# A change to a kernel

A Trainium2 kernel in raw Bass. Each change is traced through the code before it is run; then its result is given, and at the end why.

## The inputs

From the reference program:

~~~python
kernel_name = 'mk_gnn_preln_d2_gnn_r32_2545f6'
~~~

The reference program's inputs, by name, type and shape:

~~~text
x: float32 [3125, 64]
src: int32 [103125]
dst: int32 [103125]
edge_weight: float32 [103125]
node_vec: float32 [3125]
L0_gnn_w11: float32 [64, 64]
L0_gnn_b11: float32 [64]
L0_gnn_w12: float32 [64, 64]
L0_gnn_b12: float32 [64]
L0_gnn_w21: float32 [64, 128]
L0_gnn_b21: float32 [128]
L0_gnn_w22: float32 [128, 64]
L0_gnn_b22: float32 [64]
L0_gnn_w31: float32 [64, 64]
L0_gnn_b31: float32 [64]
L0_gnn_w32: float32 [64, 64]
L0_gnn_b32: float32 [64]
L1_gnn_init_w: float32 [64, 128]
L1_gnn_init_b: float32 [128]
L1_gnn_te_w1: float32 [128, 128]
L1_gnn_te_b1: float32 [128]
L1_gnn_te_w2: float32 [128, 128]
L1_gnn_te_b2: float32 [128]
L1_gnn_gat_w0: float32 [128, 256]
L1_gnn_att_src0: float32 [8, 32]
L1_gnn_att_dst0: float32 [8, 32]
L1_gnn_gat_b0: float32 [256]
L1_gnn_adj_w0: float32 [128, 256]
L1_gnn_adj_b0: float32 [256]
L1_gnn_bn_g0: float32 [256]
L1_gnn_bn_b0: float32 [256]
L1_gnn_gat_w1: float32 [256, 256]
L1_gnn_att_src1: float32 [8, 32]
L1_gnn_att_dst1: float32 [8, 32]
L1_gnn_gat_b1: float32 [256]
L1_gnn_adj_w1: float32 [256, 256]
L1_gnn_adj_b1: float32 [256]
L1_gnn_bn_g1: float32 [256]
L1_gnn_bn_b1: float32 [256]
L1_gnn_gat_w2: float32 [256, 128]
L1_gnn_att_src2: float32 [8, 16]
L1_gnn_att_dst2: float32 [8, 16]
L1_gnn_gat_b2: float32 [128]
L1_gnn_adj_w2: float32 [256, 128]
L1_gnn_adj_b2: float32 [128]
L1_gnn_bn_g2: float32 [128]
L1_gnn_bn_b2: float32 [128]
L1_gnn_out_w: float32 [128, 64]
L1_gnn_out_b: float32 [64]
~~~

## The kernel

This version passes the check below. Parts that the changes do not touch are left out, as marked.

~~~python
import itertools
from contextlib import ExitStack
import numpy as np
import concourse.bass as bass
from concourse import mybir
F32, I32, BF16 = mybir.dt.float32, mybir.dt.int32, mybir.dt.bfloat16
ALU, ACT, AX = mybir.AluOpType, mybir.ActivationFunctionType, mybir.AxisListType
R_MAX = bass.bass_isa.ReduceOp.max
P = 128
N = 3125
E = 103125
D = 64
LD = 128
HEADS = 8
TILES = -(-N // P)
T = TILES + 1
NP = T * P
LAST = N - (TILES - 1) * P
PAD = NP
BLOCK = 64
EP = -(-E // (P * 2)) * P * 2
EC = EP // P
BLOCKS = EP // BLOCK
SLOTS = 4
PER_BLOCK = BLOCK // SLOTS
DVE_TILES = T // 2
SORT_TILES = EP // P
RING = 6
TILE_AT = SLOTS
CHUNK = TILE_AT + 1
LISTED = 3
LISTS = RING // LISTED
CHUNKS = E // SLOTS + T + PER_BLOCK * T + RING
LN_EPS = BN_EPS = 1e-5
LRELU_SLOPE = 0.2
NEG = -1.0e30
HALF = LD // 2
PAIR = 2
STEPS = T // PAIR
SILU_STEPS = ((0, 2), (2, 6), (6, STEPS))
PAIRS = T // PAIR
WIDE = PAIR * P
GROUP_DST = 16
GROUPS = P // GROUP_DST
PART_RING = 2
PART_AT = 64
PART_W = GROUP_DST * PAIR * T
WEIGHT_PARTS = 3
AGG_AFTER = {1: (0, 7), 2: (7, 14), 3: (14, 20), 4: (20, T)}
TURN_AT, MID_AFTER, OUT_AFTER = 4, 5, 6
MASK_AT, NEXT_AT = 2, 6
PAIR_ORDER = {1: [12, 11, *range(0, 11)], 2: [9, 10, *range(0, 9), 11, 12]}
LISTED_AT = {i: range(*(t * T // 10 for t in (i - 3, i - 2))) for i in range(3, PAIRS)}
PAIR_HOME = {1: [i % 2 for i in range(PAIRS)], 2: [(i + 1) % 2 for i in range(PAIRS)]}
LAG = 2
STRIP = 512
STRIPS = [(n, min(STRIP, NP - n)) for n in range(0, NP, STRIP)]
GIN_MID = (64, 128, 64)
GAT_IN = (LD, 2 * LD, 2 * LD)
GAT_OUT = (2 * LD, 2 * LD, LD)
TWO_PI = 2.0 * np.pi
PI_HI = 6.28125
PI_MID = float(np.float32(np.round((TWO_PI - PI_HI) * 2.0**20) / 2.0**20))
PI_LO = float(np.float32(TWO_PI - PI_HI - PI_MID))
ROUND = 12582912.0
class Chain:
    def __init__(self, eng, sem):
        self.eng, self.sem, self.n = eng, sem, 0
    def __call__(self, ins):
        self.n += 1
        ins.then_inc(self.sem, 1)
        self.eng.wait_ge(self.sem, self.n)
    def mark(self, ins):
        self.n += 1
        ins.then_inc(self.sem, 1)
        return self.n
    def wait(self, n):
        self.eng.wait_ge(self.sem, n)
    def reset(self):
        if self.n:
            self.eng.sem_inc(self.sem, -self.n)
        self.n = 0
def take(eng, sem, n=1):
    eng.wait_ge(sem, n)
    eng.sem_inc(sem, -n)
def program(nc, a, out, debug):
    x_d, src_d, dst_d, w_d, nv_d, freq_d = (a[k] for k in ("x", "src", "dst", "edge_weight", "node_vec", "freqs"))
    def dram(name, shape, dt=F32):
        return nc.dram_tensor(name, shape, dt, kind="ExternalOutput" if name in debug else "Internal").ap()
# ... lines 90 to 101 left out
    with ExitStack() as ctx:
        def sb(name, shape, dt=F32):
            return ctx.enter_context(nc.sbuf_tensor(name, shape, dt))
        def sem(name):
            return ctx.enter_context(nc.semaphore(name))
# ... lines 107 to 178 left out
        chunks_f, start_f, zero_t = (sb(n, [P, T]) for n in ("chunks_f", "start_f", "zero_t"))
# ... lines 180 to 188 left out
        ell = [ell_list[u // LISTED][:, u % LISTED * CHUNK:(u % LISTED + 1) * CHUNK] for u in range(RING)]
        rows_all = sb("rows_all", [P, RING * SLOTS * max(gat_row)])
        rows = [rows_all[:, u * SLOTS * max(gat_row):(u + 1) * SLOTS * max(gat_row)] for u in range(RING)]
# ... lines 192 to 214 left out
        agg_sb, gin_mid = sb("agg_sb", [2 * D, WIDE]), sb("gin_mid", [P, WIDE])
        arg, turn = af[:, 0:NP], af[:, NP:2 * NP]
        emb_in, emb_mid, emb = turn, arg, turn
        x0_t = x_t[:, 0, :]
        h_t = rf[0:D, 0:NP]
        score = sb("score", [P, SLOTS, HEADS])
        lrel, ex_in = sb("lrel", [P, SLOTS + 1, HEADS]), sb("ex_in", [P, SLOTS + 1, HEADS])
        x_st = [sb(f"x_st{u}", [P, 2 * PAIR * P]) for u in range(2)]
        row_st = [sb(f"row_st{u}", [P, PAIR, max(gat_row) + HEADS]) for u in range(2)]
        row_node = [sb(f"row_node{u}", [P, PAIR], I32) for u in range(2)]
        bn_parts = sb("bn_parts", [P, 2, STEPS])
        bn_sum, bn_sq, mean, var, rstd, rtmp, scale, shift = (
            sb(n, [P, 2]) for n in ("bn_sum", "bn_sq", "mean", "var", "rstd", "rtmp", "scale", "shift"))
        ln_a, ln_b, ln_c, ln_d = (sb(n, [P, T]) for n in ("ln_a", "ln_b", "ln_c", "ln_d"))
        banks = ctx.enter_context(nc.psum_tensor("banks", [P, 8, 512], F32))
# ... lines 230 to 232 left out
        src_ps, w_ps = banks[:, 4, 0:P], banks[:, 4, P:2 * P]
        agg_ps = [banks[:, 5 + u, 0:WIDE] for u in range(2)]
        gin_mid_ps = banks[:, 7, 0:WIDE]
        gin_out_ps = banks[:, 7, WIDE:WIDE + PAIR * D].rearrange("p (j f) -> p j f", f=D)
        A_ps = [[banks[:, 4 * u + b, :] for b in range(PAIR)] for u in range(2)]
        T_ps = [banks[:, 2 + u, :] for u in range(2)]
        exp_ps = [banks[:, (0, 1, 7)[u % 3], u // 3 * 64:u // 3 * 64 + (SLOTS + 1) * HEADS].rearrange("p (r h) -> p r h", h=HEADS) for u in range(RING)]
        shrink = [exp_ps[u][:, SLOTS, :] for u in range(RING)]
        twin_ps = banks[:, 7, 0:P]
        dst_landed, tops_landed, edges_landed, vec_landed, weights_landed = (
            sem(n) for n in ("dst_landed", "tops_landed", "edges_landed", "vec_landed", "weights_landed"))
        iota_done, ident_done, ones_done, pads_ready = (sem(n) for n in ("iota_done", "ident_done", "ones_done", "pads_ready"))
        tops_ready, tops_spread, sw_ready, sw_stored = (sem(n) for n in ("tops_ready", "tops_spread", "sw_ready", "sw_stored"))
        dst_copied, count_zeroed, order_in, order_made = (sem(n) for n in ("dst_copied", "count_zeroed", "order_in", "order_made"))
# ... lines 247 to 263 left out
        ticks = {e: sem(f"ticks_{e}") for e in ("dve", "pool", "act")}
        ell_landed = [sem(f"ell_landed{n}") for n in range(LISTS)]
        ell_wrapped = sem("ell_wrapped")
        rows_free = sem("rows_free")
        rows_landed = [sem(f"rows_landed{u}") for u in range(RING)]
        tile_known = sem("tile_known")
# ... lines 270 to 296 left out
        sqrt_in, sqrt_done, exp_in, exp_done = (sem(n) for n in ("sqrt_in", "sqrt_done", "exp_in", "exp_done"))
# ... lines 298 to 300 left out
        PREP_STORES = [[len(range((PAIR * u + b) or 2 * PAIR, T, 2 * PAIR)) * 16 for b in range(PAIR)] for u in range(2)]
        LOOP_STORES = [len(range(u, STEPS, 2)) * 16 for u in range(2)]
        GROUP = 16 * SLOTS
        block = ctx.enter_context(nc.Block())
        def in_steps(eng, body):
            with eng.Fori(0, STEPS // 2) as it:
                for u in range(2):
                    body(it * 2 + u, u, it)
            body(STEPS - 1, 0, STEPS // 2)
        def plane(ap):
            return ap.rearrange("p a f -> p (a f)")
        @block.sync
        def _(sp):
            by_part = dst_d.rearrange("(p e) -> p e", p=P)
            sp.dma_start(dst_all, by_part).then_inc(dst_landed, 16)
            sp.dma_start(dst_next[0:P - 1, :], by_part[1:P, 0:1], allow_slow_non_contiguous=True).then_inc(dst_landed, 16)
            def load_tops(dst):
                sp.dma_start(tops_i, dst.rearrange("(a b k) -> a b k", a=1, k=BLOCK)[:, :, 0], allow_slow_non_contiguous=True)\
                    .then_inc(tops_landed, 16)
# ... lines 320 to 334 left out
            def sort_loads():
                with sp.Fori(0, sort_tiles) as it:
                    take(sp, sort_free)
                    at = bass.ds(it * P, P)
                    one = lambda v: v[at].rearrange("(p a) -> p a", a=1)
                    sp.dma_start(edge_dst[:, :], one(dst_d)).then_inc(edge_landed, 16)
                    sp.dma_start(edge_src[:, :], one(src_d)).then_inc(edge_landed, 16)
                    sp.dma_start(edge_sw[:, 1:2], one(w_d)).then_inc(edge_landed, 16)
# ... lines 343 to 371 left out
            def store_adj(k, u):
                take(sp, adj_made)
                sp.dma_start(adj_d[bass.ds(k, 1), :, :].rearrange("k p n -> (k p) n"), adj[u]).then_inc(adj_stored[u], 16)
            with sp.Fori(0, PAIRS // 2) as it:
                for u in range(2):
# ... lines 377 to 380 left out
            for l in (1, 2):
                for i, k in enumerate(PAIR_ORDER[l]):
# ... lines 383 to 389 left out
                    if l == 2 and i == 4:
                        sp.wait_ge(recs_landed, 16)
                        sp.dma_start(vec_d.rearrange("(t p) -> p t", p=P), recs[:, :, 3], allow_slow_non_contiguous=True).then_inc(vec_stored, 16)
                    if l == 2 and i == 6:
                        sp.wait_ge(vec_stored, 16)
# ... lines 395 to 398 left out
        def _(pool):
            g = nc.gpsimd
            chain = Chain(pool, pool_chain)
            def gather(dst, table, idx):
                return g.indirect_dma_start(out=dst, out_offset=None, in_=table,
                                            in_offset=bass.IndirectOffsetOnAxis(ap=idx, axis=0))
            def scatter(table, idx, data):
                return g.indirect_dma_start(out=table, out_offset=bass.IndirectOffsetOnAxis(ap=idx, axis=0),
                                            in_=data, in_offset=None)
            def add(table, idx, data):
                return g.indirect_dma_start(out=table, out_offset=bass.IndirectOffsetOnAxis(ap=idx, axis=0),
                                            in_=data, in_offset=None, compute_op=ALU.add)
# ... lines 411 to 424 left out
            def sort_scatters(turns_before, placing):
                with pool.Fori(0, sort_tiles) as it:
# ... lines 427 to 430 left out
                    if placing:
                        scatter(sw_d, place_i[:, 0:1], edge_sw[:, :]).then_inc(placed, 16)
                        scatter(sdst_d.rearrange("(e a) -> e a", a=1), place_i[:, 0:1], edge_dst[:, :]).then_inc(placed, 16)
                        pool.wait_ge(placed, (it + 1) * 32)
                    pool.wait_ge(counted, (it + turns_before + 1) * 16)
                    pool.sem_inc(ticks["pool"], 1)
                    pool.sem_inc(sort_free, 1)
# ... lines 438 to 445 left out
            def fetch_edges(u, got):
                take(pool, edge_pick_ready)
                for j in range(PAIR):
                    gather(edges[u][:, j, :, :].rearrange("p s c -> p (s c)"), sw_d, edge_pick[u][:, j:j + 1]).then_inc(got, 16)
# ... lines 450 to 454 left out
            def fetch_pair(u):
                fetch_edges(1 - u, edges_got)
                with pool.If(more > 0):
                    with pool.Fori(0, more):
                        fetch_edges(2, more_got)
# ... lines 460 to 474 left out
            def pick_blocks():
                take(pool, pick_ready)
                gather(pair[:, :], sw_d, pick_i[:, 0:1]).then_inc(pair_gathered, 16)
            pick_blocks()
            with pool.Fori(0, T) as t:
# ... lines 480 to 482 left out
                with pool.Fori(0, blocks) as s:
                    pick_blocks()
                    take(pool, ell_ready)
                    row = nc.s_assert_within(start + s * PER_BLOCK, 0, CHUNKS - PER_BLOCK,
                                             skip_runtime_bounds_check_because="CHUNKS has room for every tile's last block")
                    g.dma_start(ell_d[:, bass.ds(row, PER_BLOCK), :], ell_new[:, :, :]).then_inc(ell_stored, 16)
                    pool.wait_ge(ell_stored, (block_start + s) * 16 + 16)
                    pool.sem_inc(ticks["pool"], 1)
                    pool.sem_inc(ell_free_new, 1)
            pool.sem_inc(ell_done, 1)
            rounds = pool.value_load(meta[0:1, 0:1], min_val=1, max_val=CHUNKS // RING)
            pool.wait_ge(pads_stored, 3 * 16)
            def chunk_gathers(layer, table, width):
                with pool.Fori(0, rounds) as it:
                    for u in range(RING):
                        if u % LISTED == 0:
                            take(pool, ell_landed[u // LISTED], 16)
                            pool.sem_inc(tile_known, 1)
                        take(pool, rows_free)
                        for r in range(SLOTS):
                            gather(rows[u][:, r * width:(r + 1) * width], table, ell[u][:, r:r + 1])\
                                .then_inc(rows_landed[u], 16)
            def store_rows(table, width):
                def store(step, u, turn):
                    for b in range(PAIR):
                        take(pool, row_ready)
                        scatter(table, row_node[u][:, b:b + 1], row_st[u][:, b, 0:width]).then_inc(row_stored[u][b], 16)
                in_steps(pool, store)
            def rows_all_stored(loops):
                for u in range(2):
                    for b in range(PAIR):
                        pool.wait_ge(row_stored[u][b], PREP_STORES[u][b] + LOOP_STORES[u] * loops)
            pool.wait_ge(x1_stored, 16)
            for t in range(T):
                gather(x_res[:, t, :], x1_d, node_i[:, t:t + 1]).then_inc(x_gathered, 16)
            for l in range(3):
                store_rows(gat_tab[l], gat_row[l])
                rows_all_stored(1 + l)
                chunk_gathers(l, gat_tab[l], gat_row[l])
            for t in range(TILES):
                take(pool, fin_ready)
                n = P if t < TILES - 1 else LAST
# ... lines 525 to 527 left out
        def _(act):
# ... lines 529 to 536 left out
            def load(dst, src):
                act.dma_start(dst, src).then_inc(weights_landed, 16)
# ... lines 539 to 564 left out
            def sqrt(n, wide):
                take(act, sqrt_in)
                s.activation(rtmp[:, 0:wide] if n else ln_c[:, :], var[:, 0:wide] if n else ln_b[:, :],
                             ACT.Sqrt).then_inc(sqrt_done, 1)
            sqrt(0, 0)
            def keep_part(u, c):
                n = c % PART_RING
                take(act, part_made[n])
                act.sem_inc(hot_free[n], 1)
                s.activation(adj_cells[u][:, :, :, c * GROUP_DST:(c + 1) * GROUP_DST], part_cells[n], ACT.Copy).then_inc(part_free[n], 1)
            def keep_agg(u):
                take(act, agg_made)
                s.activation(agg_sb[:, :], agg_ps[u], ACT.Copy).then_inc(agg_copied, 1)
            def keep_mid(l):
                m = GIN_MID[l]
                take(act, mid_made[0])
                s.activation(gin_mid[0:m, :], gin_mid_ps[0:m, :], ACT.Relu, bias=b1[l][:, 0:1]).then_inc(mid_copied[0], 1)
            def keep_pair(u, first=False):
                for c in range(GROUPS):
                    if c == 0:
                        take(act, adj_stored[u], 16)
                    keep_part(u, c)
                    if c == max(AGG_AFTER) and not first:
                        keep_agg(1 - u)
                    if c == MID_AFTER and not first:
                        keep_mid(0)
# ... lines 591 to 613 left out
            def keep_emb(i):
                n, width = STRIPS[i]
                take(act, B_made[i % 2])
                s.activation(emb[:, n:n + width], banks[:, 2 + i % 2, 0:width], ACT.Identity, bias=te_b2[:, 0:1]).then_inc(B_free[i % 2], 1)
            for i, (n, width) in enumerate(STRIPS):
                take(act, mid_made[i % 2])
                s.activation(emb_mid[:, n:n + width], banks[:, i % 2, 0:width], ACT.Silu, bias=te_b1[:, 0:1]).then_inc(mid_copied[i % 2], 1)
                if i:
                    keep_emb(i - 1)
            keep_emb(i)
            sqrt(0, 0)
            for i, (n, width) in enumerate(STRIPS):
                take(act, ht_made)
                s.activation(h_t[:, n:n + width], banks[0:D, i % 2, 0:width], ACT.Copy).then_inc(ht_copied, 1)
            def load_list(n, at):
                act.dma_start(ell_list[n][:, :], ell_d[:, at + n * LISTED:at + (n + 1) * LISTED, :].rearrange("p k c -> p (k c)") if isinstance(at, int)
                              else ell_d[:, bass.ds(at + n * LISTED, LISTED), :].rearrange("p k c -> p (k c)")).then_inc(ell_landed[n], 16)
            take(act, ell_done)
            rounds = act.value_load(meta[0:1, 0:1], min_val=1, max_val=CHUNKS // RING)
            for n in range(LISTS):
                load_list(n, 0)
            act.dma_start(ell_d[:, bass.ds(rounds * RING, RING), :], ell_d[:, 0:RING, :]).then_inc(ell_wrapped, 16)
            strip = 0
            for l in range(3):
                width, c = gat_row[l], head[l]
                def keep_rows(step, u, turn):
                    take(act, A_made)
                    for b in range(PAIR):
                        act.wait_ge(row_stored[u][b], turn * 16 + (LOOP_STORES[u] * l + PREP_STORES[u][b]))
                        act.sem_inc(ticks["act"], 1)
                        s.activation(row_st[u][:, b, 0:width + HEADS], A_ps[u][b][:, 0:width + HEADS], ACT.Copy).then_inc(row_made, 1)
                        s.activation(row_node[u][:, b:b + 1], recs[:, bass.ds(step * PAIR + b, 1), 2], ACT.Copy).then_inc(row_ready, 1)
                in_steps(act, keep_rows)
                for f in range(kout[l]):
                    for n, w in STRIPS:
                        u = strip % 2
                        take(act, res_made[u])
                        s.activation(y_t[:, f, n:n + w], T_ps[u][:, 0:w], ACT.Identity, bias=gat_b[l][:, f:f + 1]).then_inc(res_copied[u], 1)
                        strip += 1
                s.activation(shrink[RING - 1], zero_t[:, 0:HEADS], ACT.Exp)
                act.wait_ge(ell_wrapped, 16)
                with act.Fori(0, rounds) as it:
                    for u in range(RING):
                        take(act, exp_in)
                        s.activation(exp_ps[u], ex_in[:, :, :], ACT.Exp).then_inc(rows_free, 1)
                        s.activation(rows[u][:, 0:SLOTS * width].rearrange("p (r h q) -> p r h q", h=HEADS, q=c + 1)[:, :, :, c],
                                     ex_in[:, 0:SLOTS, :], ACT.Exp).then_inc(exp_done, 1)
                        if u % LISTED == LISTED - 1:
                            load_list(u // LISTED, (it + 1) * RING)
                def keep_means(step, u, turn):
                    take(act, xT_made)
                    for f in range(kout[l]):
                        made, col = T_ps[u][:, f * PAIR * P:(f + 1) * PAIR * P], bass.ds(step, 1)
                        if isinstance(step, int):
                            real = N - step * PAIR * P
                            s.activation(y_t[:, f, N:NP], made[:, real:], ACT.Copy)
                            last = s.activation(y_t[:, f, N - real:N], made[:, 0:real], ACT.Copy, accum_out=bn_parts[:, f, col])
                        else:
                            last = s.activation(y_t[:, f, bass.ds(step * (PAIR * P), PAIR * P)], made, ACT.Copy, accum_out=bn_parts[:, f, col])
                    last.then_inc(means_kept, 1)
                in_steps(act, keep_means)
                junk_t = [af[:, f * N:(f + 1) * N] for f in range(kout[l])]
                take(act, bn_in)
                for f in range(kout[l]):
                    last = s.activation(junk_t[f], y_t[:, f, 0:N], ACT.Square, bias=mean[:, f:f + 1], accum_out=bn_sq[:, f:f + 1])
                last.then_inc(bn_done, 1)
                sqrt(1, kout[l])
                take(act, silu_in)
                for low, high in SILU_STEPS:
                    n = slice(low * PAIR * P, high * PAIR * P)
                    for f in range(kout[l]):
                        last = s.activation(x_t[:, f, n], y_t[:, f, n], ACT.Silu, bias=shift[:, f:f + 1], scale=scale[:, f:f + 1])
                    last.then_inc(silu_done, high - low)
            for n in range(LISTS):
                act.wait_ge(ell_landed[n], 16)
        @block.tensor
        def _(pe):
            t = nc.tensor
            take(pe, ones_done)
            pe.wait_ge(ident_done, 1)
            take(pe, order_known["pe"])
            sort_tiles = pe.value_load(sort_i[0:1, 0:1], min_val=0, max_val=SORT_TILES)
            def sort_spreads():
                with pe.Fori(0, sort_tiles):
                    take(pe, key_ready_to_spread)
                    t.transpose(twin_ps, key_wide[:, :], ident[:, :]).then_inc(key_spread, 1)
            with pe.If(sort_tiles > 0):
                sort_spreads()
                take(pe, key_ready_to_spread)
                t.matmul(twin_ps[:, 0:1], later[:, :], node_sum[:, :], start=True, stop=True).then_inc(key_spread, 1)
                sort_spreads()
            take(pe, tops_ready)
            for n in range(0, BLOCKS, 512):
                m = min(512, BLOCKS - n)
                last = t.matmul(tops_ps[:, n:n + m], ones[0:1, :], tops_f[:, n:n + m], start=True, stop=True)
            last.then_inc(tops_spread, 1)
            def turn_edges(u):
                take(pe, edge_w_ready)
                take(pe, turned_free)
                t.transpose(src_ps, edges[u][:, :, :, 0].rearrange("p j s -> p (j s)"), ident[:, :])
                t.transpose(w_ps, edge_w[:, :, :].rearrange("p j s -> p (j s)"), ident[:, :]).then_inc(edges_turned, 1)
            def part(c, made):
                n = c % PART_RING
                take(pe, hot_ready[n])
                take(pe, part_free[n])
                for q in range(GROUP_DST):
                    for k in range(WEIGHT_PARTS):
                        last = t.matmul(part_ps[n][:, q, :], hi_hot[n][:, q, :], lo_w[n][k][:, q, :], start=(k == 0), stop=(k == WEIGHT_PARTS - 1))
                last.then_inc(made, 1)
            def aggregate(own, h, u, bank, r_first, r_last):
                if r_first == 0:
                    for j in range(PAIR):
                        t.matmul(agg_ps[bank][0:D, j * P:(j + 1) * P], own[:, j, :], ident[:, :], start=(j == 0), stop=False, tile_position=(0, 0))
                for r in range(r_first, r_last):
                    low = r % 2 * D
                    last = t.matmul(agg_ps[bank][low:low + D, :], h[:, r, :], adj[u][:, r * WIDE:(r + 1) * WIDE],
                                    start=(r == 1), stop=(r >= T - 2), tile_position=(0, low))
                if r_last == T:
                    last.then_inc(agg_made, 1)
            def gin_hidden(l):
                take(pe, agg_copied)
                take(pe, B_free[0])
                t.matmul(gin_mid_ps[0:GIN_MID[l], :], w1[l][:, :], agg_sb[:, :], start=True, stop=True).then_inc(mid_made[0], 1)
            def gin_out(l):
                take(pe, mid_copied[0])
                for j in range(PAIR):
                    last = t.matmul(gin_out_ps[:, j, :], gin_mid[0:GIN_MID[l], j * P:(j + 1) * P], w2[l][:, :], start=True, stop=True)
                last.then_inc(B_made[0], 1)
            def build_pair(u, first=False):
                for c in range(GROUPS):
                    if c == TURN_AT:
# ... lines 745 to 796 left out
            def emb_out(i):
                n, width = STRIPS[i]
                take(pe, mid_copied[i % 2])
                take(pe, B_free[i % 2])
                t.matmul(banks[:, 2 + i % 2, 0:width], te_w2[:, :], emb_mid[:, n:n + width], start=True, stop=True).then_inc(B_made[i % 2], 1)
            for i, (n, width) in enumerate(STRIPS):
                t.matmul(banks[:, i % 2, 0:width], te_w1[:, :], emb_in[:, n:n + width], start=True, stop=True).then_inc(mid_made[i % 2], 1)
                if i:
                    emb_out(i - 1)
# ... lines 806 to 810 left out
            for i, (n, width) in enumerate(STRIPS):
                if i >= 2:
                    pe.wait_ge(ht_copied, i - 1)
                for k in range(0, width, P):
                    last = t.transpose(banks[0:D, i % 2, k:k + P], h_in[:, (n + k) // P, :], ident[:, :])
                last.then_inc(ht_made, 1)
            for i, (n, width) in enumerate(STRIPS):
                pe.wait_ge(ht_copied, i + 1)
                if i >= 2:
                    pe.wait_ge(x0_added, i - 1)
                t.matmul(banks[:, 2 + i % 2, 0:width], init_w[:, :], h_t[:, n:n + width], start=True, stop=True).then_inc(x0_made, 1)
            take(pe, gat_w_ready)
            strip = 0
            for l in range(3):
                width = gat_row[l]
                def rows_of(step, u, turn):
                    take(pe, x_staged)
                    for b in range(PAIR):
                        for j in range(kin[l]):
                            last = t.matmul(A_ps[u][b][:, 0:width + HEADS], x_st[u][:, (j * PAIR + b) * P:(j * PAIR + b + 1) * P], gat_w[l][:, j, :],
                                            start=(j == 0), stop=(j == kin[l] - 1))
                    last.then_inc(A_made, 1)
# ... lines 833 to 843 left out
                def turn_means(step, u, turn):
                    take(pe, x_staged)
                    for b in range(PAIR):
                        for f in range(kout[l]):
                            to = T_ps[u][:, (f * PAIR + b) * P:(f * PAIR + b + 1) * P]
                            t.matmul(to, x_st[u][:, (b * kout[l] + f) * P:(b * kout[l] + f + 1) * P], ident[:, :], start=True, stop=False)
                            last = t.matmul(to, ident[:, :], y_t[:, f, bass.ds((step * PAIR + b) * P, P)], start=False, stop=True)
                    last.then_inc(xT_made, 1)
                in_steps(pe, turn_means)
            def out_rows(step, u, turn):
                take(pe, x_staged)
                for b in range(PAIR):
                    last = t.matmul(A_ps[u][0][:, b * D:(b + 1) * D], x_st[u][:, b * P:(b + 1) * P], out_w[:, :], start=True, stop=True)
                last.then_inc(A_made, 1)
            in_steps(pe, out_rows)
        @block.vector
        def _(dve):
            v = nc.vector
            link = Chain(dve, dve_chain)
            def signal(sm, n=1):
                dve.sem_inc(sm, n)
# ... lines 865 to 973 left out
                def spread(s):
                    return s[:, :].unsqueeze(2).to_broadcast([P, T, D])
# ... lines 976 to 988 left out
            def newton(y, sq, tmp):
                link(v.tensor_tensor(tmp, y, y, ALU.mult))
                link(v.tensor_tensor(tmp, tmp, sq, ALU.mult))
                link(v.tensor_scalar(tmp, tmp, -0.5, 1.5, ALU.mult, ALU.add))
                link(v.tensor_tensor(y, y, tmp, ALU.mult))
# ... lines 994 to 1002 left out
            def pick_edges(u, k):
                link(v.tensor_scalar(edge_pick[u][:, :], rp_all[:, bass.ds(k * PAIR, PAIR)] if not isinstance(k, int) else rp_all[:, k * PAIR:(k + 1) * PAIR],
                                     float(EP), None, ALU.min))
                signal(edge_pick_ready)
# ... lines 1007 to 1028 left out
            def of_pair_at(k):
                return slice(k, k + 1) if isinstance(k, int) else bass.ds(k, 1)
            def of_pair(ap, k):
                return ap[:, k * PAIR:(k + 1) * PAIR] if isinstance(k, int) else ap[:, bass.ds(k * PAIR, PAIR)]
            def h_of_pair(h, k):
                return h[:, k * PAIR:(k + 1) * PAIR, :] if isinstance(k, int) else h[:, bass.ds(k * PAIR, PAIR), :]
            def weigh_edges(u, deg_of):
                for j in range(PAIR):
                    last = v.scalar_tensor_tensor(edge_w[:, j, :], slot_f[:, :], deg_of(j), edges[u][:, j, :, 1], ALU.is_lt, ALU.mult)
                link(last)
                signal(edge_w_ready)
            def twice(t):
                return t[:, :].unsqueeze(2).to_broadcast([P, P, 2])
# ... lines 1042 to 1060 left out
                def pairs(ap):
                    return ap.rearrange("p q (h e) -> p q h e", e=2)
                def lanes(width):
                    return lane[:, 0:width].rearrange("p (h e) -> p h e", e=2).unsqueeze(1).to_broadcast([P, GROUP_DST, width // 2, 2])
                def each(two, width):
                    return two[:, of, :].unsqueeze(2).to_broadcast([P, GROUP_DST, width // 2, 2])
# ... lines 1067 to 1073 left out
            def keep_hidden(k, dst):
                take(dve, B_made[0])
                at = h_of_pair(dst, k)
                link(v.tensor_tensor(at, gin_out_ps, b2[0][:, :].unsqueeze(1).to_broadcast([P, PAIR, D]), ALU.add))
                signal(B_free[0])
                link(v.tensor_scalar(at, at, 0.0, None, ALU.max))
# ... lines 1080 to 1130 left out
            def rank_of(t):
                link(v.tensor_scalar(junk, key_all, key[:, t:t + 1], None, ALU.is_gt, ALU.add, accum_out=rank[:, t:t + 1]))
            def send_recs():
                take(dve, keys_counted)
                link(v.tensor_scalar(rank[:, DVE_TILES:], rank_a[:, DVE_TILES:], float(NP - 1), 0.5, ALU.add, ALU.mult))
                v.tensor_copy(rec[:, :, 3], vec[:, :])
                link(v.tensor_copy(rank_i[:, :], rank[:, :]))
                signal(rec_ready)
            def gat_weights():
                for l in range(3):
                    c = head[l]
                    for j in range(kin[l]):
                        rows_w = gat_w[l][:, j, 0:gat_row[l]].rearrange("p (h q) -> p h q", h=HEADS)
                        by_head = x_st[0][:, 0:GAT_OUT[l]].rearrange("p (h c) -> p h c", h=HEADS)
                        for e, to in enumerate((rows_w[:, :, c], gat_w[l][:, j, gat_row[l]:])):
                            link(v.tensor_tensor(by_head, rows_w[:, :, 0:c], att[l][:, e, :].rearrange("p (h c) -> p h c", h=HEADS), ALU.mult))
                            link(v.tensor_reduce(to, by_head, AX.X, ALU.add))
                    link(v.tensor_tensor(gat_b[l][:, :], gat_b[l][:, :], adj_b[l][:, :], ALU.add))
                signal(gat_w_ready)
            def ceil_div(dst, shift):
                link(v.tensor_scalar(chunks_f[:, :], deg_max[:, :], float((1 << shift) - 1), None, ALU.add))
                link(v.tensor_copy(tmp_i[:, :], chunks_f[:, :]))
                link(v.tensor_scalar(dst, tmp_i[:, :], shift, None, ALU.arith_shift_right))
            def starts(dst, counts):
                link(v.tensor_copy(chunks_f[:, :], counts))
                link(v.tensor_tensor_scan(start_f[:, :], zero_t[:, :], chunks_f[:, :], 0.0, ALU.add, ALU.add))
                v.tensor_scalar(cnt[:, 0:1], start_f[:, T - 1:T], (RING - 1) / 2, 1.0 / RING, ALU.add, ALU.mult)
                link(v.tensor_tensor(first_blk_at[:, :], start_f[:, :], chunks_f[:, :], ALU.subtract))
                link(v.tensor_copy(dst, first_blk_at[:, :]))
            def pick():
                link(v.tensor_scalar(pick_i[:, 0:1], at_blk[:, :], float(EP), None, ALU.min))
                signal(pick_ready)
            def plan_tiles():
# ... lines 1164 to 1183 left out
                pick()
            def list_tile(t):
                v.tensor_copy(blocks_left[:, :], blocks_f[:, t:t + 1])
                link(v.tensor_copy(left[:, :], recs[:, t, 1:2]))
# ... lines 1188 to 1254 left out
                if i >= 8 and i < PAIRS - 1:
                    next(sin, None)
            for _ in sin:
                pass
            rounds = dve.value_load(meta[0:1, 0:1], min_val=1, max_val=CHUNKS // RING)
            link.reset()
            def chunk_tile(u):
                return nc.values_load(ell[u][0:1, TILE_AT:TILE_AT + 1], engines=(mybir.EngineType.DVE,), min_val=0, max_val=T - 1,
                                      skip_runtime_bounds_check_because="list_tile writes the numbers of T tiles and no others")
            def in_turn(first, second):
                first(0, 0)
                link.reset()
                with dve.Fori(0, STEPS // 2) as it:
                    for u in range(2):
                        first(it * 2 + (u + 1), 1 - u)
                        second(it * 2 + u, u)
                    link.reset()
                second(STEPS - 1, 0)
                link.reset()
            def tiles_of(t, step):
                return t[:, bass.ds(step * PAIR, PAIR), :]
            def columns_of(t, k, step):
                return t[:, 0:k, bass.ds(step * (PAIR * P), PAIR * P)]
            def halves(x, k):
                return x[:, 0:k * PAIR * P].rearrange("p (k n) -> p k n", k=k)
            def tile_of(t, tile):
                return plane(t[:, bass.ds(tile, 1), :])
            dve.wait_ge(x_gathered, 16 * T)
# ... lines 1283 to 1289 left out
            for l in range(3):
# ... lines 1291 to 1294 left out
                def stage(step, u):
                    if l:
                        take(dve, silu_done)
                    link(v.tensor_copy(halves(x_st[u], kin[l]), columns_of(x_t, kin[l], step)))
                    signal(x_staged)
                def keep_rows(step, u):
                    take(dve, row_made, PAIR)
                    v.tensor_copy(tiles_of(sums, step), row_st[u][:, :, 0:width])
                    link(v.tensor_copy(tiles_of(sd, step), row_st[u][:, :, width:width + HEADS]))
                in_turn(stage, keep_rows)
                link(v.tensor_tensor(m_all[:, :, :], sums_h[:, :, :, c], sd[:, :, :], ALU.add))
                v.memset(sums_h[:, :, :, c], 1.0)
                link(v.scalar_tensor_tensor(m_all[:, :, :], m_all[:, :, :], LRELU_SLOPE, m_all[:, :, :], ALU.mult, ALU.max))
                link.reset()
                row_h = [rows[u][:, 0:SLOTS * width].rearrange("p (r h q) -> p r h q", h=HEADS, q=c + 1) for u in range(RING)]
                def known_tile(u):
                    if u % LISTED == 0:
                        take(dve, tile_known)
                    return chunk_tile(u)
                with dve.Fori(0, rounds) as it:
                    def weigh(u, tile):
                        dve.wait_ge(rows_landed[u], (it + rounds * l + 1) * GROUP)
                        signal(ticks["dve"])
                        now = bass.ds(tile, 1)
                        v.tensor_copy(lrel[:, SLOTS, :], plane(m_all[:, now, :]))
                        link(v.tensor_tensor(score[:, :, :], row_h[u][:, :, :, c], sd[:, now, :].to_broadcast([P, SLOTS, HEADS]), ALU.add))
                        link(v.scalar_tensor_tensor(lrel[:, 0:SLOTS, :], score[:, :, :], LRELU_SLOPE, score[:, :, :], ALU.mult, ALU.max))
                        link(v.tensor_reduce(plane(m_all[:, now, :]), lrel[:, :, :].rearrange("p r h -> p h r"), AX.X, ALU.max))
                        v.tensor_tensor(ex_in[:, :, :], lrel[:, :, :], m_all[:, now, :].to_broadcast([P, SLOTS + 1, HEADS]), ALU.subtract)\
                            .then_inc(exp_in, 1)
                    def fold(u, tile):
                        at = sums_h[:, bass.ds(tile, 1), :, :].rearrange("p a h q -> p (a h) q")
                        dve.wait_ge(exp_done, u + 1)
                        v.tensor_tensor(at, at, shrink[u].unsqueeze(2).to_broadcast([P, HEADS, c + 1]), ALU.mult)
                        msg = row_h[u][:, :, :, 0:c]
                        link(v.tensor_tensor(msg, msg, exp_ps[u][:, 0:SLOTS, :].unsqueeze(3).to_broadcast([P, SLOTS, HEADS, c]), ALU.mult))
                        half = SLOTS // 2
                        while half:
                            low, high = rows[u][:, 0:half * width], rows[u][:, half * width:2 * half * width]
                            link(v.tensor_tensor(low, low, high, ALU.add))
                            half //= 2
                        at = tile_of(sums, tile)
                        link(v.tensor_tensor(at, at, rows[u][:, 0:width], ALU.add))
                    known = [known_tile(0), known_tile(1)]
                    weigh(0, known[0])
                    for u in range(RING):
                        if u + 1 < RING:
                            dve.wait_ge(exp_done, u + 1)
                            weigh(u + 1, known[u + 1])
                        fold(u, known[u])
                        if u + 2 < RING:
                            known.append(known_tile(u + 2))
                    link.reset()
                    signal(exp_done, -RING)
                link(v.reciprocal(den[:, :, :], sums_h[:, :, :, c]))
                def stage_means(step, u):
                    link(v.tensor_tensor(x_st[u][:, 0:PAIR * wide].rearrange("p (t h c) -> p t h c", t=PAIR, c=c),
                                         tiles_of(sums, step).rearrange("p t (h q) -> p t h q", h=HEADS)[:, :, :, 0:c],
                                         tiles_of(den, step).unsqueeze(3).to_broadcast([P, PAIR, HEADS, c]), ALU.mult))
                    signal(x_staged)
                def means_done(step, u):
                    take(dve, means_kept)
# ... lines 1357 to 1374 left out
            def stage_out(step, u):
                take(dve, silu_done)
                link(v.tensor_copy(halves(x_st[u], 1), columns_of(x_t, 1, step)))
                signal(x_staged)
            def add_out(step, u):
                take(dve, A_made)
                at = tiles_of(x_res, step)
                link(v.tensor_tensor(at, at, A_ps[u][0][:, 0:PAIR * D].rearrange("p (t f) -> p t f", f=D), ALU.add))
                signal(fin_ready, PAIR)
            in_turn(stage_out, add_out)
WEIGHTS = 1 + 3 * 5 + 6 + sum(2 + GAT_IN[l] // P + 1 + 4 * (GAT_OUT[l] // P) for l in range(3)) + 2
ZERO_FILLS = TILES + 1
ZERO_FIRST = 12
def kernel(**inputs):
# ... lines 1389 to 1392 left out
    def padded(x, n, fill):
        y = np.full((n,), fill, x.dtype)
        y[:x.shape[0]] = x
        return y
# ... lines 1397 to 1401 left out
    arrays["freqs"] = np.tile(np.float32(1.0 / 10000.0) ** steps, 2)
    aps = {k: nc.dram_tensor(f"in_{k}", x.shape, mybir.dt.from_np(x.dtype), kind="ExternalInput").ap() for k, x in arrays.items()}
    out = nc.dram_tensor("out", (N, D), F32, kind="ExternalOutput").ap()
# ... lines 1405 to 1408 left out
~~~

## The check

Each version is built for the chip and then run in the instruction-level simulator with its race detector on. The run must end, and the outputs must be finite and agree with the reference within bounds. A version can fail by a data race, a semaphore race, a deadlock, NaN or inf, wrong values, a read of memory that it has not written, or a refusal by the build. The simulator fills memory that was never written with NaN and refuses most reads of bytes that still belong to an earlier tile. The race detector takes semaphore waits and drains, with what follows from them, as order. Queue order serves between TensorE's matmuls and transposes, except in the row-tile case below; on another engine it does not order a compute instruction's write after an earlier compute instruction's read, whatever the distance. It also counts as data races, when nothing orders them, two engines on one PSUM bank and 32-partition quadrant, reads included; two matmuls from different row tiles of one tiling mode into one bank and quadrant; and two Pool instructions in which different Q7 cores both read or both write the same 16 partitions, the cores being counted from each operand's start partition. A wait on an engine's compute instruction covers its earlier compute instructions. Most reads of SBUF or PSUM bytes last written under another tensor's name are refused, padding included.

## Change 1, to the kernel above

~~~diff
--- before.py
+++ after.py
@@ -53,6 +53,7 @@
 LISTED_AT = {i: range(*(t * T // 10 for t in (i - 3, i - 2))) for i in range(3, PAIRS)}
 PAIR_HOME = {1: [i % 2 for i in range(PAIRS)], 2: [(i + 1) % 2 for i in range(PAIRS)]}
 LAG = 2
+AHEAD = 2
 STRIP = 512
 STRIPS = [(n, min(STRIP, NP - n)) for n in range(0, NP, STRIP)]
 GIN_MID = (64, 128, 64)
@@ -218,6 +219,7 @@
         x0_t = x_t[:, 0, :]
         h_t = rf[0:D, 0:NP]
         score = sb("score", [P, SLOTS, HEADS])
+        exp_warm = sb("exp_warm", [P, HEADS])
         lrel, ex_in = sb("lrel", [P, SLOTS + 1, HEADS]), sb("ex_in", [P, SLOTS + 1, HEADS])
         x_st = [sb(f"x_st{u}", [P, 2 * PAIR * P]) for u in range(2)]
         row_st = [sb(f"row_st{u}", [P, PAIR, max(gat_row) + HEADS]) for u in range(2)]
@@ -236,8 +238,7 @@
         gin_out_ps = banks[:, 7, WIDE:WIDE + PAIR * D].rearrange("p (j f) -> p j f", f=D)
         A_ps = [[banks[:, 4 * u + b, :] for b in range(PAIR)] for u in range(2)]
         T_ps = [banks[:, 2 + u, :] for u in range(2)]
-        exp_ps = [banks[:, (0, 1, 7)[u % 3], u // 3 * 64:u // 3 * 64 + (SLOTS + 1) * HEADS].rearrange("p (r h) -> p r h", h=HEADS) for u in range(RING)]
-        shrink = [exp_ps[u][:, SLOTS, :] for u in range(RING)]
+        msg_ps = [banks[:, 3 * u:3 * u + 3, :].rearrange("p b n -> p (b n)") for u in range(2)]
         twin_ps = banks[:, 7, 0:P]
         dst_landed, tops_landed, edges_landed, vec_landed, weights_landed = (
             sem(n) for n in ("dst_landed", "tops_landed", "edges_landed", "vec_landed", "weights_landed"))
@@ -492,16 +493,18 @@
             pool.sem_inc(ell_done, 1)
             rounds = pool.value_load(meta[0:1, 0:1], min_val=1, max_val=CHUNKS // RING)
             pool.wait_ge(pads_stored, 3 * 16)
+            def known_list(n):
+                take(pool, ell_landed[n], 16)
+                pool.sem_inc(tile_known, 1)
             def chunk_gathers(layer, table, width):
                 with pool.Fori(0, rounds) as it:
                     for u in range(RING):
-                        if u % LISTED == 0:
-                            take(pool, ell_landed[u // LISTED], 16)
-                            pool.sem_inc(tile_known, 1)
                         take(pool, rows_free)
                         for r in range(SLOTS):
                             gather(rows[u][:, r * width:(r + 1) * width], table, ell[u][:, r:r + 1])\
                                 .then_inc(rows_landed[u], 16)
+                        if u % LISTED == LISTED - 1:
+                            known_list((u + 1) // LISTED % LISTS)
             def store_rows(table, width):
                 def store(step, u, turn):
                     for b in range(PAIR):
@@ -515,6 +518,7 @@
             pool.wait_ge(x1_stored, 16)
             for t in range(T):
                 gather(x_res[:, t, :], x1_d, node_i[:, t:t + 1]).then_inc(x_gathered, 16)
+            known_list(0)
             for l in range(3):
                 store_rows(gat_tab[l], gat_row[l])
                 rows_all_stored(1 + l)
@@ -650,14 +654,15 @@
                         take(act, res_made[u])
                         s.activation(y_t[:, f, n:n + w], T_ps[u][:, 0:w], ACT.Identity, bias=gat_b[l][:, f:f + 1]).then_inc(res_copied[u], 1)
                         strip += 1
-                s.activation(shrink[RING - 1], zero_t[:, 0:HEADS], ACT.Exp)
+                msg_h = [msg_ps[u][:, 0:(SLOTS + 1) * width].rearrange("p (r h q) -> p r h q", h=HEADS, q=c + 1) for u in range(2)]
+                act_chain(s.activation(exp_warm[:, :], zero_t[:, 0:HEADS], ACT.Exp))
                 act.wait_ge(ell_wrapped, 16)
                 with act.Fori(0, rounds) as it:
                     for u in range(RING):
                         take(act, exp_in)
-                        s.activation(exp_ps[u], ex_in[:, :, :], ACT.Exp).then_inc(rows_free, 1)
-                        s.activation(rows[u][:, 0:SLOTS * width].rearrange("p (r h q) -> p r h q", h=HEADS, q=c + 1)[:, :, :, c],
-                                     ex_in[:, 0:SLOTS, :], ACT.Exp).then_inc(exp_done, 1)
+                        s.activation(msg_h[u % 2][:, :, :, c], ex_in[:, :, :], ACT.Exp).then_inc(rows_free, 1)
+                        s.activation(rows[u][:, 0:SLOTS // 2 * width].rearrange("p (r h q) -> p r h q", h=HEADS, q=c + 1)[:, :, :, c],
+                                     ex_in[:, 0:SLOTS // 2, :], ACT.Exp).then_inc(exp_done, 1)
                         if u % LISTED == LISTED - 1:
                             load_list(u // LISTED, (it + 1) * RING)
                 def keep_means(step, u, turn):
@@ -684,7 +689,7 @@
                     for f in range(kout[l]):
                         last = s.activation(x_t[:, f, n], y_t[:, f, n], ACT.Silu, bias=shift[:, f:f + 1], scale=scale[:, f:f + 1])
                     last.then_inc(silu_done, high - low)
-            for n in range(LISTS):
+            for n in range(1, LISTS):
                 act.wait_ge(ell_landed[n], 16)
         @block.tensor
         def _(pe):
@@ -1258,9 +1263,13 @@
                 pass
             rounds = dve.value_load(meta[0:1, 0:1], min_val=1, max_val=CHUNKS // RING)
             link.reset()
+            tile_reg = [dve.alloc_register(f"tile_of_chunk{n}") for n in range(AHEAD + 1)]
+            def load_tile(u):
+                if u % LISTED == 0:
+                    take(dve, tile_known)
+                dve.reg_load(tile_reg[u % (AHEAD + 1)], ell[u][0:1, TILE_AT:TILE_AT + 1])
             def chunk_tile(u):
-                return nc.values_load(ell[u][0:1, TILE_AT:TILE_AT + 1], engines=(mybir.EngineType.DVE,), min_val=0, max_val=T - 1,
-                                      skip_runtime_bounds_check_because="list_tile writes the numbers of T tiles and no others")
+                return dve.snap(tile_reg[u % (AHEAD + 1)], min_val=0, max_val=T - 1)
             def in_turn(first, second):
                 first(0, 0)
                 link.reset()
@@ -1307,45 +1316,51 @@
                 link(v.scalar_tensor_tensor(m_all[:, :, :], m_all[:, :, :], LRELU_SLOPE, m_all[:, :, :], ALU.mult, ALU.max))
                 link.reset()
                 row_h = [rows[u][:, 0:SLOTS * width].rearrange("p (r h q) -> p r h q", h=HEADS, q=c + 1) for u in range(RING)]
-                def known_tile(u):
-                    if u % LISTED == 0:
-                        take(dve, tile_known)
-                    return chunk_tile(u)
-                with dve.Fori(0, rounds) as it:
-                    def weigh(u, tile):
-                        dve.wait_ge(rows_landed[u], (it + rounds * l + 1) * GROUP)
-                        signal(ticks["dve"])
-                        now = bass.ds(tile, 1)
-                        v.tensor_copy(lrel[:, SLOTS, :], plane(m_all[:, now, :]))
-                        link(v.tensor_tensor(score[:, :, :], row_h[u][:, :, :, c], sd[:, now, :].to_broadcast([P, SLOTS, HEADS]), ALU.add))
-                        link(v.scalar_tensor_tensor(lrel[:, 0:SLOTS, :], score[:, :, :], LRELU_SLOPE, score[:, :, :], ALU.mult, ALU.max))
-                        link(v.tensor_reduce(plane(m_all[:, now, :]), lrel[:, :, :].rearrange("p r h -> p h r"), AX.X, ALU.max))
-                        v.tensor_tensor(ex_in[:, :, :], lrel[:, :, :], m_all[:, now, :].to_broadcast([P, SLOTS + 1, HEADS]), ALU.subtract)\
-                            .then_inc(exp_in, 1)
-                    def fold(u, tile):
-                        at = sums_h[:, bass.ds(tile, 1), :, :].rearrange("p a h q -> p (a h) q")
-                        dve.wait_ge(exp_done, u + 1)
-                        v.tensor_tensor(at, at, shrink[u].unsqueeze(2).to_broadcast([P, HEADS, c + 1]), ALU.mult)
-                        msg = row_h[u][:, :, :, 0:c]
-                        link(v.tensor_tensor(msg, msg, exp_ps[u][:, 0:SLOTS, :].unsqueeze(3).to_broadcast([P, SLOTS, HEADS, c]), ALU.mult))
-                        half = SLOTS // 2
-                        while half:
-                            low, high = rows[u][:, 0:half * width], rows[u][:, half * width:2 * half * width]
-                            link(v.tensor_tensor(low, low, high, ALU.add))
-                            half //= 2
-                        at = tile_of(sums, tile)
-                        link(v.tensor_tensor(at, at, rows[u][:, 0:width], ALU.add))
-                    known = [known_tile(0), known_tile(1)]
-                    weigh(0, known[0])
+                msg_h = [msg_ps[u][:, 0:(SLOTS + 1) * width].rearrange("p (r h q) -> p r h q", h=HEADS, q=c + 1) for u in range(2)]
+                def weigh(u, tile, turn):
+                    dve.wait_ge(rows_landed[u], (turn + rounds * l + 1) * GROUP)
+                    signal(ticks["dve"])
+                    now = bass.ds(tile, 1)
+                    v.tensor_copy(lrel[:, SLOTS, :], plane(m_all[:, now, :]))
+                    link(v.tensor_tensor(score[:, :, :], row_h[u][:, :, :, c], sd[:, now, :].to_broadcast([P, SLOTS, HEADS]), ALU.add))
+                    link(v.scalar_tensor_tensor(lrel[:, 0:SLOTS, :], score[:, :, :], LRELU_SLOPE, score[:, :, :], ALU.mult, ALU.max))
+                    link(v.tensor_reduce(plane(m_all[:, now, :]), lrel[:, :, :].rearrange("p r h -> p h r"), AX.X, ALU.max))
+                    v.tensor_tensor(ex_in[:, :, :], lrel[:, :, :], m_all[:, now, :].to_broadcast([P, SLOTS + 1, HEADS]), ALU.subtract)\
+                        .then_inc(exp_in, 1)
+                def fold(u, tile):
+                    at = sums_h[:, bass.ds(tile, 1), :, :].rearrange("p a h q -> p (a h) q")
+                    dve.wait_ge(exp_done, u + 1)
+                    v.tensor_tensor(at, at, msg_h[u % 2][:, SLOTS, :, c].unsqueeze(2).to_broadcast([P, HEADS, c + 1]), ALU.mult)
+                    for r, to in ((SLOTS // 2, msg_h[u % 2]), (0, row_h[u])):
+                        of = slice(r, r + SLOTS // 2)
+                        made = link.mark(v.tensor_tensor(to[:, of, :, 0:c], row_h[u][:, of, :, 0:c],
+                                                         msg_h[u % 2][:, of, :, c].unsqueeze(3).to_broadcast([P, SLOTS // 2, HEADS, c]), ALU.mult))
+                    load_tile((u + AHEAD) % RING)
+                    link.wait(made)
+                    pairs = msg_ps[u % 2][:, SLOTS // 2 * width:SLOTS * width]
+                    link(v.tensor_tensor(pairs, rows[u][:, 0:SLOTS // 2 * width], pairs, ALU.add))
+                    at = tile_of(sums, tile)
+                    for r in range(SLOTS // 2, SLOTS):
+                        link(v.tensor_tensor(at, at, msg_ps[u % 2][:, r * width:(r + 1) * width], ALU.add))
+                def one_round(turn, last):
+                    now = chunk_tile(0)
                     for u in range(RING):
-                        if u + 1 < RING:
+                        if u + 1 < RING or not last:
+                            after = chunk_tile((u + 1) % RING)
                             dve.wait_ge(exp_done, u + 1)
-                            weigh(u + 1, known[u + 1])
-                        fold(u, known[u])
-                        if u + 2 < RING:
-                            known.append(known_tile(u + 2))
+                            weigh((u + 1) % RING, after, turn + (u + 1) // RING)
+                        fold(u, now)
+                        now = after
                     link.reset()
                     signal(exp_done, -RING)
+                if l == 0:
+                    for u in range(AHEAD):
+                        load_tile(u)
+                weigh(0, chunk_tile(0), 0)
+                link.reset()
+                with dve.Fori(0, rounds - 1) as it:
+                    one_round(it, False)
+                one_round(rounds - 1, True)
                 link(v.reciprocal(den[:, :, :], sums_h[:, :, :, c]))
                 def stage_means(step, u):
                     link(v.tensor_tensor(x_st[u][:, 0:PAIR * wide].rearrange("p (t h c) -> p t h c", t=PAIR, c=c),
~~~

### Trace

1. The diff, hunk by hunk.
 - `AHEAD = 2`: a depth constant.
 - `exp_warm`: a new SBUF tile, [P, 8] fp32, 32 bytes per partition.
 - `exp_ps` and `shrink` (banks 0, 1, 7) go. `msg_ps` comes: banks 0-2 for u=0, banks 3-5 for u=1.
 - Pool: list arrival moves to `known_list`, called once before the layers and after chunks 2 and 5. It touches `ell_landed` and `tile_known`.
 - ACT: the warm-up Exp goes to `exp_warm` under `act_chain`; exps go to `msg_h[u % 2]`; only slots 0-1 get weights in `rows`.
 - ACT tail: waits only for `ell_landed[1]`.
 - DVE: three registers, `load_tile`, and `chunk_tile` by `snap`.
 - DVE loop: `weigh` crosses rounds, `fold` works partly in PSUM, and the last round is peeled. `exp_done`, `exp_in`, `rows_landed` and `m_all` are touched.

2. PSUM extents. With `GAT_OUT` 256, c=32, so `width` is 8·33=264 and `(SLOTS + 1) * width` is 1320 fp32. Layer 2 has c=16, width 136, 680 fp32. Both fit in 3·512=1536. The operands cross bank borders, but only TensorE output is held to one bank; the advanced-details page of the Trainium skill lists one instruction reading several PSUM banks. A crossing write by DVE or ACT is not spelled out there. It uses 4-byte elements, which the PSUM write rule asks for.

3. Does any DVE instruction take two PSUM tensors? The Trainium skill's PSUM page permits one. The rescale reads `at` (SBUF) and `msg_h`. Both products read `row_h` (SBUF) and the exp column in PSUM. The pair sum reads `rows` (SBUF) and `pairs` (PSUM). The last adds read `at` and `msg_ps`. Each has exactly one.

4. Coverage of bytes read. ACT writes column c of slots 0-4 in `msg_h`. DVE writes columns 0:c of slots 2-3. The flat read `msg_ps[..., 2w:4w]` therefore finds every byte written. Slot 4 is read only in column c. `rows[u][:, 0:2w]` has products in 0:c and ACT's exps in c. Slots 0+2 and 1+3 are summed, then both are added to `sums`, so each slot counts once, and the denominators in column c get four exps. The initial value 1.0 is rescaled by slot 4. The arithmetic agrees with the old tree.

5. Order inside `fold`. The rescale and two products write disjoint bytes: `sums`, `msg_h` slots 2-3, `rows` slots 0-1. `link.wait(made)` waits for the last product, and that covers the earlier two. The pair sum and both additions are each linked. `mark` raises `n`, so `link.reset()` removes the right count.

6. Can ACT write a bank that DVE reads? Order is weigh(1), fold(0), weigh(2), fold(1). ACT's exp for chunk 2 writes banks 0-2 after `exp_in` from weigh(2), which follows fold(0)'s linked last add. During fold(1), DVE uses banks 3-5. At the border, weigh(0) of the next round precedes fold(5): the exp goes to banks 0-2, and fold(5) is on banks 3-5. RING is even, so parity carries over.

7. Banks 2-5 are newly shared with `T_ps` and `A_ps[1]`. ACT read those earlier in the layer. A later ACT write after an ACT read needs a wait; `act_chain(s.activation(exp_warm...))` completes before the loop, covering the earlier reads. PE's strips are all taken through `res_made` beforehand (PE's side, 833-843, is left out). Afterwards PE writes `T_ps` only after `take(pe, x_staged)`, signalled by `stage_means` after the final fold. The definition of `act_chain` lies in an omitted line; nothing printed contradicts its use as a `Chain`.

8. `exp_in` and `exp_done` counts. DVE sends 1 before the loop, 6 in each of rounds−1 trips, and 5 in the peeled round: 6·rounds. ACT takes 6·rounds. `exp_done` loses 6 per round, rounds times, and ends at 0.

9. Is `signal(exp_done, -RING)` racing with ACT's seventh increment? At that point weigh(0) of the next round has been sent, so the value goes 6→0→1 or 7→1. The next `wait_ge(exp_done, 1)` comes after DVE's own subtraction and only the seventh increment can meet it. The repeated `wait_ge(exp_done, 6)` in fold(5) was already met by the wait before weigh(0). The increments all come from ACT in order. This is consuming by the waiter while the producer runs on, the shape of `take`. No ambiguous wait results.

10. `lrel`, `ex_in`, `m_all`: every further weigh is preceded by `wait_ge(exp_done, u + 1)`, covering the previous subtract and both ACT reads of `ex_in`. Across the border the same holds with 6, then with 1 after the subtraction.

11. Row buffers. The k-th `rows_free` means weigh(k), hence fold(k−2), is complete, as formerly in mid-round. The old border put weigh(6) after fold(5); the new one puts it after fold(4). The starting credit is not printed. Reuse of chunk j's slot needs fold(j−6), so credits up to 4 are safe; the mid-round positions of the old loop already demanded that limit. Gather 6 needs credit no later than from exp 5, which does not wait for it, so weigh(6) before fold(5) does not deadlock.

12. List traffic, first round. `known_list(0)` takes `ell_landed[0]`. After gather 2, list 1 is taken. After gather 5, list 0 is taken again, loaded by ACT after exp 2. DVE takes `tile_known` at load_tile(0) before layer 0, at fold(1) for chunk 3, and at fold(4) for the next chunk 0. weigh(5) already needed gather 5 before fold(4), and exp 2 is past, so that take ends. Increments are 1+2·3·rounds; takes are the same number.

13. Overwrite of lists. List 0 is reloaded after exp 2; chunk 2's tile is loaded in fold(0), before weigh(2). List 1 is reloaded after exp 5; chunk 5 is loaded in fold(3), before weigh(5). The gathers have landed by then. In the last round the load reads the wrapped copy, ordered by `ell_wrapped`, so layers 1 and 2 start with chunks 0 and 1 in the registers. The final list 0 load is consumed by Pool, leaving only list 1 for ACT's tail wait: `range(1, LISTS)` fits.

14. Registers. fold(u) uses register u%3, the weigh before it (u+1)%3, and `load_tile` writes (u+2)%3, so no live one is overwritten, also across the border (6 is a multiple of 3). `snap` is taken after each load. Each layer holds 13 snaps plus one before the loop; whether the builder frees them is not shown.

15. The loop bound. E alone needs at least about 201 chunks, so `rounds` is well above 1 and `Fori(0, rounds - 1)` has trips. For weigh(0) of the next round, `turn + 1` asks for one more GROUP, matching cumulative `rows_landed[0]`; the peeled round does not weigh beyond its end.

16. Weighing. No fault follows from the printed lines. The riskiest new access is ACT's exp for the next round's chunk 0 into banks 0-2 while fold(5) runs; it is closed by `msg_ps[u % 2]` parity together with fold(4)'s linked additions. The residue is the builder's handling of registers and `act_chain`. The forecast is a pass.

Verdict before the run: it passes the check (chance of passing: 77 in 100).

### Result

The version passed the check. It also gave the right result on a Trainium2 chip.

## Why change 1 passed

A near version deadlocked:

~~~text
DeadlockException: Deadlock detected!
simulate(): machine quiescent with 8 timeline(s) still parked — deadlock:
  Core 0: DVE waits for an instruction of its own.
  The program has branches, so an instruction said to be still to come may never run.
  Core 0: DVE is stuck at I-13274 (TensorScalarPtr, kernel.py:1326): dve_chain (Sem155) is 1 and must be >= 4. DVE I-13266 (TensorTensor, kernel.py:1325) adds 1 on each pass of its loop, and DVE is stuck in that loop at I-13274; 352 more instructions would add to it; DVE I-13128 (EventSemaphore, just after kernel.py:1307) has lowered it.
[cut]
~~~

From that version to this one:

~~~diff
--- before.py
+++ after.py
@@ -1358,4 +1358,5 @@
                         load_tile(u)
                 weigh(0, chunk_tile(0), 0)
+                link.reset()
                 with dve.Fori(0, rounds - 1) as it:
                     one_round(it, False)
~~~

The easiest place to break was the chain count at the loop entrance. `Chain.n` is a Python number fixed when the code is traced, while the semaphore changes at run time. `weigh(0, chunk_tile(0), 0)` runs before the loop and makes three `link` calls, so `n` is 3. The added `link.reset()` after it subtracts 3 and sets `n` to 0, so the first wait in the body asks for 1 and the semaphore is 0 at the start of every trip.

In the near version that line is absent. The body is traced with `n` starting at 3, so its first linked instruction waits for 4. On the first trip the semaphore already holds 3 and the wait is met. The reset at the end of the body subtracts 3 + 48 = 51 and leaves 0. On the second trip `score` adds 1 and the wait still asks for 4: "is 1 and must be >= 4", in the words of the message, at the TensorScalarPtr after that TensorTensor. DVE alone adds to this semaphore, so it waits for itself.

The rule comes from the code of `Chain` together with `Fori`, and the message confirms it.

The trace in hindsight. The PSUM reasoning of steps 3 and 6 and the counts of steps 8, 12 and 14 recount correctly. What decided the case went unchecked: step 5 says "`link.reset()` removes the right count" for the round, but no step counted the chain on entry to the loop, where three links of the hoisted `weigh(0)` precede the body. Step 16 names bank parity as the riskiest access, and so misses it. Steps 7, 11 and 14 rested on unprinted matters: PE's strip lines and the definition of `act_chain`, the starting credit of `rows_free`, and the freeing of snaps. The pass in the simulator settles these for the checker, and the correct chip result shows that the run worked there.

To carry over. When a loop is pipelined by hoisting a helper that waits on a build-time counter, check that counter and semaphore are equal at entry and at the back edge, on the second trip as well as the first.
